# A change to a kernel

A Trainium2 kernel in raw Bass. Each change is traced through the code before it is run; then its result is given, and at the end why.

## The inputs

From the reference program:

~~~python
kernel_name = 'mk_xattn_ffn_d1_seqx_r2_65e051'
~~~

The reference program's inputs, by name, type and shape:

~~~text
x: float32 [32, 256, 512]
ctx_1024: float32 [32, 256, 512]
L0_xattn_Wt: float32 [256, 256]
L0_xattn_Wp: float32 [256, 256]
L0_xattn_Wg: float32 [256, 256]
L0_xattn_Wz: float32 [8, 32, 32]
L0_xattn_gamma: float32 [256]
L0_xattn_beta: float32 [256]
L0_ffn_w_gate: float32 [1408, 512]
L0_ffn_w_up: float32 [1408, 512]
L0_ffn_w_down: float32 [512, 1408]
~~~

## The kernel

This version passes the check below. Parts that the changes do not touch are left out, as marked.

~~~python
from contextlib import ExitStack
import concourse.bass as bass
from concourse import mybir
P = 128
F32 = mybir.dt.float32
F16 = mybir.dt.float16
F32R = mybir.dt.float32r
U32 = mybir.dt.uint32
ALU = mybir.AluOpType
ACT = mybir.ActivationFunctionType
AX_X = mybir.AxisListType.X
RMAX = bass.bass_isa.ReduceOp.max
BLK = 16
EPS = 1e-5
SCALE = 0.125
SIXTH = 1.0 / 6.0
TINY = 1e-12
EXPONENT = 0x7F800000
SNAP = 1.5 * 2.0 ** 22
SNAP_BELOW = 1.0 - 2.0 ** -22
XS = 2.0 ** 8
QS = 2.0 ** 10
def at_least(eng, sem, n):
    if isinstance(n, int) and n <= 0:
        return
    eng.wait_ge(sem, n)
def wait_apart(eng, always, sem, n):
    eng.wait_ge(always, 1)
    eng.wait_ge(sem, n)
def build(nc, x, ctx_in, Wt, Wp, Wg, Wz, gamma, beta, w_gate, w_up, w_down, out):
    NB, C, D = x.shape
    H = w_gate.shape[0]
    G = Wz.shape[0]
    CG = C // G
    HT = C // P
    NT = NB * HT
    KD = D // P
    KH = H // P
    GROUPS = 4
    GW = H // GROUPS
    XB, HB = D // BLK, H // BLK
    SETS = [(0, 4), (4, 4), (8, 3)]
    assert HT == 2 and KD == 4 and KH == 11 and GW <= 512 and GW % BLK == 0 and CG == 32
    WCOLS = KD * H
    WCH = WCOLS // H
    HALF = WCOLS // 2
    PARTS = ((0, 0), (0, 1), (1, 0))
    with ExitStack() as stack:
        def sb(name, shape, dt=F32):
            return stack.enter_context(nc.sbuf_tensor(name, shape, dt))
        def psum(name, shape, dt=F32):
            return stack.enter_context(nc.psum_tensor(name, shape, dt))
        def sem(name):
            return stack.enter_context(nc.semaphore(name))
        pairs = psum("pairs", [P, 2, 2, 512])
        tbank = psum("tbank", [P, 2, 4, P])
        obank = psum("obank", [P, D])
        ubank = psum("ubank", [P, D])
        ident = sb("ident", [P, P])
        minus_ident = sb("minus_ident", [P, P], F16)
        gmean = sb("gmean", [P, P])
        minus_half = sb("minus_half", [P, 2])
        eps_col = sb("eps_col", [P, 2])
        snap_minus = sb("snap_minus", [P, 1])
        gb = sb("gb", [P, 2, HT])
        early = sb("early", [P, 2 * GW + 2 * D])
        w_nat = early[:, 0:3 * HT * C].rearrange("p (n h c) -> p n h c", n=3, h=HT)
        wz_bd = sb("wz_bd", [P, HT, P])
        wzT = sb("wzT", [P, HT, P])
        wpT, wgT, wuT = ([sb(f"{n}_{part}", [P, HT, C], F32R) for part in ("hi", "lo")] for n in ("wpT", "wgT", "wuT"))
        w1 = [[sb(f"w_{n}_{part}", [P, KD, H], F16) for part in ("hi", "lo")] for n in ("gate", "up")]
        w2_parts = sb("w2_parts", [P, 2, KH, D], F16)
        w2 = [w2_parts[:, part] for part in range(2)]
        up_staged = w2_parts[:].rearrange("p a k n -> p (a k n)").bitcast(F32)
        raw = sb("raw", [P, 3, HALF])
        w_rinv = sb("w_rinv", [P, WCOLS // BLK])
        w_scale = [sb(f"w_scale{n}", [P, WCOLS // BLK]) for n in range(2)]
        w_max = sb("w_max", [P, 3, 2])
        w_pow = sb("w_pow", [P, 3, 2])
        w_unit = sb("w_unit", [P, 3])
# ... lines 81 to 106 left out
        xT = [[sb(f"xT{s}_{part}", [P, KD, P], F16) for part in ("hi", "lo")] for s in range(2)]
        silu = early[:, 0:2 * GW].rearrange("p (a b) -> p a b", a=2)
        h = sb("h", [P, H])
        hm = sb("hm", [P, H])
        hq = sb("hq", [P, H])
        h_amax = sb("h_amax", [P, HB])
        h_scale = sb("h_scale", [P, HB])
        h_rinv = sb("h_rinv", [P, HB])
        h_unit = sb("h_unit", [P, HB])
        h_row = sb("h_row", [P, 2])
        h_pow = sb("h_pow", [P, 2])
        o_unit = sb("o_unit", [P, 2])
        hT_parts = sb("hT_parts", [P, 2, KH, P], F16)
        hT = [hT_parts[:, part] for part in range(2)]
        o_sb = early[:, 2 * GW:].rearrange("p (a b) -> p a b", a=2)
        wy = (early[:, 0:H], h[:, :], hq[:, :])
        wm = (hm[:, :], hT_parts[:].rearrange("p a k n -> p (a k n)").bitcast(F32))
        consts_made = sem("consts_made")
        ident_made = sem("ident_made")
        diag_zeroed = sem("diag_zeroed")
        vectors_loaded = sem("vectors_loaded")
        attw_loaded = sem("attw_loaded")
        diag_loaded = sem("diag_loaded")
        raw_loaded = [sem(f"raw_loaded{f}") for f in range(6)]
        minus_made = sem("minus_made")
        attw_in_psum = sem("attw_in_psum")
        attw_copied = sem("attw_copied")
        w_amax_done = sem("w_amax_done")
        w_rowmax_done = sem("w_rowmax_done")
        w_allmax_done = sem("w_allmax_done")
        w_scale_done = sem("w_scale_done")
        w_rinv_done = sem("w_rinv_done")
        w_small = sem("w_small")
        w_unit_done = sem("w_unit_done")
        w_y_done = sem("w_y_done")
        w_exp_done = sem("w_exp_done")
        w_snap_done = sem("w_snap_done")
        w_t_done = sem("w_t_done")
        w_r_done = sem("w_r_done")
        w_q_done = sem("w_q_done")
        w_turned = sem("w_turned")
        w_hi_done = sem("w_hi_done")
# ... lines 149 to 168 left out
        pg_summed = sem("pg_summed")
# ... lines 170 to 225 left out
        def blocks(ap):
            return ap.rearrange("p (b e) -> p b e", e=BLK)
        def over_block(ap):
            n = ap.shape[1]
            return ap.unsqueeze(2).to_broadcast([P, n, BLK])
# ... lines 231 to 239 left out
                    for k0, nk in SETS:
                        cols = [r * H + (k0 + k) * P for k in range(nk)]
                        weight_sets.append((m, cols, r,
                                            [w2[part][:, k0:k0 + nk, r * P:(r + 1) * P] for part in range(2)]))
        sets_of_half = sum(1 for m, cols, *_ in weight_sets if m * WCOLS + cols[0] < HALF)
        def staged_half(f):
            return up_staged[:, (f - 2) * HALF:(f - 1) * HALF] if f in (2, 3) else raw[:, (0, 1, 0, 0, 2, 0)[f], :]
        def staged(m, col, width):
            return staged_half(2 * m + col // HALF)[:, col % HALF:col % HALF + width]
        def sets_of_chunk(n):
            return [(k, m, cols, dst) for k, (m, cols, chunk, dst) in enumerate(weight_sets) if WCH * m + chunk == n]
        PHASES = 3 * WCH + 1
        FINAL = sets_of_chunk(3 * WCH - 1)
        assert len(FINAL) == 3
        def rest_bank(k):
            return obank if k >= FINAL[0][0] else pairs[:, 1, k % 2, :]
        block = stack.enter_context(nc.Block())
        @block.sync
        def _(sp):
            def load_x(b):
                at_least(sp, q_norm, HT * b)
                at_least(sp, xc_ready, HT * b)
                sp.dma_start(x_in[:], x_dram[b]).then_inc(x_loaded, 16)
            def load_ctx(b):
                at_least(sp, c_ready, HT * b)
                at_least(sp, xc_ready, HT * b)
                sp.dma_start(c_in[:], c_dram[b]).then_inc(c_loaded, 16)
            def load_raw(f):
                m, n = divmod(f, 2)
                dst = staged_half(f)
                if m == 2:
                    sp.dma_start(dst.rearrange("p (r k) -> p r k", k=H),
                                 raw_dram[m][:, 2 * n:2 * n + 2, :]).then_inc(raw_loaded[f], 16)
                else:
                    r, rest = divmod(HALF, D)
                    whole = dst[:, 0:r * D] if n == 0 else dst[:, rest:]
                    part = dst[:, r * D:] if n == 0 else dst[:, 0:rest]
# ... lines 277 to 279 left out
            def store(j, s):
                sp.wait_ge(o_ready, j + 1)
                sp.dma_start(o_dram[j], o_sb[:, s, :]).then_inc(o_written[s], 16)
            load_x(0)
            with nc.allow_non_contiguous_dma("512 numbers"):
                for n, w in enumerate((gamma, beta)):
                    sp.dma_start(gb[:, n, :], w.rearrange("(h p) -> p h", p=P)).then_inc(vectors_loaded, 16)
            for f in range(5):
                load_raw(f)
# ... lines 289 to 292 left out
            def body(i):
                ahead = not isinstance(i, int) or i + 2 < NB
                for s in range(HT):
                    j = HT * i + s
                    if ahead and s == 0:
                        load_x(i + 2)
                    if ahead and s == 1:
                        load_ctx(i + 2)
                    if not isinstance(j, int) or j > 0:
                        store(j - 1, 1 - s)
# ... lines 303 to 311 left out
        def _(pe):
            def scores(t, s, pair):
                pe.wait_ge(q_ready, (t - s) + HT)
                for n, (wT, src, done) in enumerate(((wpT, q_parts, p_done), (wgT, c_parts, g_done),
                                                     (wuT, c_parts, u_done))):
                    if n == 1:
                        pe.wait_ge(c_ready, (t - s) + HT)
                    if n == 2:
                        at_least(pe, u_copied, t)
                        at_least(pe, w_ready, t)
                    dst = ubank[:, :] if n == 2 else pairs[:, pair, n, :]
                    for k in range(HT):
                        for wpart, part in PARTS:
                            mm = pe.matmul(dst, wT[wpart][:, k, s * P:(s + 1) * P], src[part][:, k, :],
                                           start=(k == 0 and wpart == 0 and part == 0), stop=(k == HT - 1 and wpart == 1))
                    mm.then_inc(done, 1)
            def group_means(t):
                pe.wait_ge(u_copied, t + 1)
                pe.wait_ge(pg_summed, t + 1)
                pe.wait_ge(rowst_ready, t + 1)
                pe.matmul(ubank[:, 0:3], gmean[:, :], rowst[:, :], start=True, stop=True).then_inc(grp_done, 1)
            def group_spread(t):
                pe.wait_ge(sq_steps, 2 * t + 2)
                pe.wait_ge(grp_copied, t + 1)
                pe.matmul(ubank[:, 4:5], gmean[:, :], att[:, 1:2], start=True, stop=True).then_inc(spread_done, 1)
            def turn_x(t, bank):
                pe.wait_ge(xq_ready, t + 1)
                for k in range(KD):
                    mm = pe.transpose(bank[:, k * P:(k + 1) * P], xq[:, k * P:(k + 1) * P], ident[:, :])
                mm.then_inc(x_turned, 1)
            def turn_h(j, r):
                pe.wait_ge(hq_ready, 3 * j + r + 1)
                k0, nk = SETS[r]
                for k in range(nk):
                    mm = pe.transpose(tbank[:, (r + 1) % 2, k, :], hq[:, (k0 + k) * P:(k0 + k + 1) * P], ident[:, :])
                mm.then_inc(h_turned, 1)
            def hidden(j, s, c):
                pair = (s + 1 + c) % 2
                for k in range(KD):
                    for part, wpart in PARTS:
                        for n in range(2):
                            mm = pe.matmul(pairs[:, pair, n, 0:GW], xT[s][part][:, k, :],
                                           w1[n][wpart][:, k, c * GW:(c + 1) * GW],
                                           start=(k == 0 and part == 0 and wpart == 0), stop=(k == KD - 1 and part == 1))
                mm.then_inc(gu_done, 1)
            def output(j):
                at_least(pe, o_ready, j)
                for r, (k0, nk) in enumerate(SETS):
                    pe.wait_ge(h_lo_done, 3 * j + r + 1)
                    for k in range(k0, k0 + nk):
                        for part, wpart in PARTS:
                            mm = pe.matmul(obank[:, :], hT[part][:, k, :], w2[wpart][:, k, :],
                                           start=(k == 0 and part == 0 and wpart == 0), stop=(k == KH - 1 and part == 1))
                mm.then_inc(o_done, 1)
            def turn_weights(weight_set):
                k, m, cols, _ = weight_set
                pe.wait_ge(w_q_done, WCH * m + weight_sets[k][2] + 1)
                at_least(pe, w_hi_done, k - 1)
                for c, col in enumerate(cols):
                    mm = pe.transpose(tbank[:, k % 2, c, :], staged(m, col, P), ident[:, :])
                mm.then_inc(w_turned, 1)
            def turn_weights_again(weight_set):
                k, m, cols, _ = weight_set
                at_least(pe, w_lo_done, k if weight_set in FINAL else k - 1)
                for c, col in enumerate(cols):
                    pe.matmul(rest_bank(k)[:, c * P:(c + 1) * P], staged(m, col, P), ident[:, :],
                              start=(c == 0), stop=False)
            def rest_of_weights(weight_set):
                k, _, cols, dst = weight_set
                pe.wait_ge(w_hi_done, k + 1)
                pe.matmul(rest_bank(k)[:, 0:len(cols) * P].rearrange("p (c n) -> p c n", n=P), minus_ident[:, :], dst[0],
                          start=False, stop=True).then_inc(w_rest_done, 1)
            pe.wait_ge(ident_made, 2)
            pe.wait_ge(attw_loaded, 48)
            for n in range(2):
                for k in range(HT):
                    for s in range(HT):
                        mm = pe.transpose(tbank[:, n, k * HT + s, :], w_nat[:, 1 + n, s, k * P:(k + 1) * P], ident[:, :])
                mm.then_inc(attw_in_psum, 1)
            pe.wait_ge(diag_loaded, 16 * G)
            for s in range(HT):
                mm = pe.transpose(obank[:, s * P:(s + 1) * P], wz_bd[:, s, :], ident[:, :])
            mm.then_inc(attw_in_psum, 1)
            pe.wait_ge(attw_copied, 3)
            pe.wait_ge(attw_split, 1)
            for k in range(HT):
                for s in range(HT):
                    mm = pe.matmul(tbank[:, 0, k * HT + s, :], w_nat[:, 0, s, k * P:(k + 1) * P], wzT[:, s, :],
                                   start=True, stop=True)
            mm.then_inc(attw_in_psum, 1)
            pe.wait_ge(attw_split, 3)
            pe.wait_ge(consts_made, 1)
            pe.wait_ge(minus_made, 1)
            for n in range(PHASES):
                sets = sets_of_chunk(n - 2)
                for one, before in zip(sets + [None], [None] + sets):
                    if one:
                        turn_weights(one)
                    if before:
                        rest_of_weights(before)
                    if one:
                        turn_weights_again(one)
                t, step = divmod(n - 1, 6)
                if step == 0 and 0 <= t < HT:
                    at_least(pe, pg_summed, t)
                    scores(t, t, 0)
                    group_means(t)
                if step == 1 and t < HT:
                    group_spread(t)
                if n == 7:
                    turn_x(0, obank)
            def body(i):
                more = not isinstance(i, int) or i + 1 < NB
                for s in range(HT):
                    j = HT * i + s
                    first = isinstance(j, int) and j == 0
                    if more:
                        at_least(pe, h_done, GROUPS * (j - 1) + 3)
                        if first:
                            pe.wait_ge(pg_summed, 2)
                        scores(j + 2, s, s)
                    pe.wait_ge(x_lo_done, j + 1)
                    if first:
                        pe.wait_ge(w_lo_done, FINAL[0][0])
                    for c in range(GROUPS):
                        if c == 1 and more:
                            pe.wait_ge(pg_summed, j + 3)
                        else:
                            at_least(pe, h_done, GROUPS * j + (c - 1 if c else 0))
                        hidden(j, s, c)
                        if first:
                            a, b, last = FINAL
                            for step, one in (((turn_weights, a), (turn_weights, b), (turn_weights_again, a)),
                                              ((rest_of_weights, a),),
                                              ((turn_weights, last), (turn_weights_again, b), (rest_of_weights, b)),
                                              ((turn_weights_again, last), (rest_of_weights, last)))[c]:
                                step(one)
                        if c > 0 and not first:
                            if c != 2:
                                at_least(pe, h_lo_done, 3 * (j - 1) + (c - 2 if c == 3 else 0))
                            turn_h(j - 1, c - 1)
                        if c == 1 and more:
                            group_means(j + 2)
                        if c == 2 and more:
                            group_spread(j + 2)
                    if not first:
# ... lines 458 to 473 left out
        def _(act):
            def copy_p(t, pair):
                act.wait_ge(p_done, t + 1)
                at_least(act, pg_summed, t)
                nc.scalar.copy(p_sb[:, :], pairs[:, pair, 0, :]).then_inc(p_copied, 1)
            def copy_u(t):
                act.wait_ge(u_done, t + 1)
                at_least(act, u_stats, t)
                at_least(act, v_ready, t)
                nc.scalar.copy(u_sb[:, :], ubank[:, :]).then_inc(u_copied, 1)
            def affine(t):
                act.wait_ge(aff_steps, 8 * t + 8)
                at_least(act, x1_ready, t)
                nc.scalar.activation(v_sb[:, :], u_sb[:, :], ACT.Identity, bias=att[:, 10:11],
                                     scale=att[:, 8:9]).then_inc(v_ready, 1)
            def split_hi(dst, bank, n, turned, count, done):
                act.wait_ge(turned, count)
                nc.scalar.copy(dst, tbank[:, bank, 0:n, :]).then_inc(done, 1)
            def ctx_hi(b):
                act.wait_ge(c_loaded, 16 * b + 16)
                at_least(act, u_done, HT * b)
                nc.scalar.copy(c_parts[0][:, :, :], c_in[:, :, :]).then_inc(c_hi_done, 1)
            def q_hi(b):
                act.wait_ge(q_norm, HT * b + HT)
                at_least(act, p_done, HT * b)
                nc.scalar.copy(q_parts[0][:, :, :], q[:, :, :]).then_inc(q_hi_done, 1)
            def snap(buf, exp_done, count, done):
                act.wait_ge(exp_done, count)
                nc.scalar.activation(buf, buf, ACT.Relu, bias=snap_minus[:, :], scale=SNAP).then_inc(done, 1)
            def weights_hi(weight_set):
                k, _, cols, dst = weight_set
                split_hi(dst[0], k % 2, len(cols), w_turned, k + 1, w_hi_done)
            def weights_lo(weight_set):
                k, _, cols, dst = weight_set
                act.wait_ge(w_rest_done, k + 1)
                nc.scalar.copy(dst[1], rest_bank(k)[:, 0:len(cols) * P].rearrange("p (c n) -> p c n",
                                                                                 n=P)).then_inc(w_lo_done, 1)
            act.wait_ge(diag_zeroed, 1)
            for g in range(G):
                r = (g % (P // CG)) * CG
                act.dma_start(wz_bd[r:r + CG, g // (P // CG), r:r + CG], Wz[g]).then_inc(diag_loaded, 16)
            for n, w in enumerate((Wt, Wp, Wg)):
                act.dma_start(w_nat[:, n], w.rearrange("(h p) c -> p h c", p=P)).then_inc(attw_loaded, 16)
            act.dma_start(c_in[:], c_dram[0]).then_inc(c_loaded, 16)
            act.wait_ge(ident_made, 2)
            nc.scalar.activation(minus_ident[:, :], ident[:, :], ACT.Identity, scale=-1.0).then_inc(minus_made, 1)
            for n, (dst, src) in enumerate(((wpT[0], tbank[:, 0]), (wgT[0], tbank[:, 1]), (wzT, obank), (wuT[0], tbank[:, 0]))):
                act.wait_ge(attw_in_psum, n + 1)
                nc.scalar.copy(dst[:, :, :].rearrange("p a b -> p (a b)"),
                               obank[:, 0:HT * P] if n == 2 else src.rearrange("p a b -> p (a b)")).then_inc(attw_copied, 1)
                if n == 1:
                    ctx_hi(0)
            q_hi(0)
            act.wait_ge(consts_made, 1)
            for n in range(PHASES):
                if n < 3 * WCH:
                    snap(wm[n % 2], w_exp_done, n + 1, w_snap_done)
                sets = sets_of_chunk(n - 2)
                for one, before in zip(sets + [None], [None] + sets):
                    if one:
                        weights_hi(one)
                    if before:
                        weights_lo(before)
                t, step = divmod(n - 1, 6)
                if 0 <= t < HT:
                    if step == 0:
                        copy_p(t, 0)
                        copy_u(t)
                    if step == 2:
                        affine(t)
                if n == 5:
                    snap(xm[:, :], x_exp_done, 1, x_snap_done)
                if n == 7:
                    act.wait_ge(x_turned, 1)
                    nc.scalar.copy(xT[0][0][:, :, :].rearrange("p k n -> p (k n)"), obank[:, :]).then_inc(x_hi_done, 1)
                    ctx_hi(1)
                if n == 9:
                    q_hi(1)
            def body(i):
                ahead = not isinstance(i, int) or i + 2 < NB
                more = not isinstance(i, int) or i + 1 < NB
                for s in range(HT):
                    j = HT * i + s
                    first = isinstance(j, int) and j == 0
                    if more:
                        copy_p(j + 2, s)
                    if not first:
                        snap(hm[:, :], h_exp_done, j, h_snap_done)
                    if more:
                        copy_u(j + 2)
                    if ahead and s == 1:
                        ctx_hi(i + 2)
                    for c in range(GROUPS):
                        act.wait_ge(gu_done, GROUPS * j + c + 1)
                        at_least(act, h_done, GROUPS * j + c - 1)
                        if first and c == 0:
                            act.wait_ge(w_q_done, 3 * WCH)
                        nc.scalar.activation(silu[:, c % 2, :], pairs[:, (s + 1 + c) % 2, 0, 0:GW], ACT.Silu,
                                             scale=w_unit[:, 0:1]).then_inc(silu_done, 1)
                        if first:
                            for one in (FINAL[0:2], (), FINAL[2:], ())[c]:
                                weights_hi(one)
                            for one in ((), FINAL[0:1], FINAL[1:2], FINAL[2:])[c]:
                                weights_lo(one)
                        if c == 0 and ahead and s == 1:
                            q_hi(i + 2)
                        if c > 0 and not first:
                            k0, nk = SETS[c - 1]
                            split_hi(hT[0][:, k0:k0 + nk, :], c % 2, nk, h_turned, 3 * (j - 1) + c, h_hi_done)
                        if c == 2 and (more or s == 0):
                            snap(xm[:, :], x_exp_done, j + 2, x_snap_done)
                        if c == 2 and more:
                            affine(j + 2)
                    if more or s == 0:
# ... lines 588 to 597 left out
        def _(dve):
            def to_y(y, src, rinv, done):
                nc.vector.scalar_tensor_tensor(out=blocks(y), in0=blocks(src), scalar=SNAP_BELOW, in1=over_block(rinv),
                                               op0=ALU.mult, op1=ALU.mult).then_inc(done, 1)
            def power(m, y, done):
                nc.vector.tensor_scalar(m.bitcast(U32), y.bitcast(U32), EXPONENT, None, ALU.bitwise_and).then_inc(done, 1)
            def snap_add(y, m, done):
                nc.vector.scalar_tensor_tensor(out=y, in0=m, scalar=SNAP, in1=y, op0=ALU.add, op1=ALU.add).then_inc(done, 1)
            def snap_back(y, m, done):
                nc.vector.scalar_tensor_tensor(out=y, in0=m, scalar=SNAP, in1=y, op0=ALU.add,
                                               op1=ALU.subtract).then_inc(done, 1)
            def to_q(q_out, y, scale, factor, done):
                nc.vector.scalar_tensor_tensor(out=blocks(q_out), in0=blocks(y), scalar=-factor, in1=over_block(scale),
                                               op0=ALU.mult, op1=ALU.mult).then_inc(done, 1)
            def block_max(dst, src, done):
                nc.vector.tensor_reduce(dst, blocks(src), AX_X, ALU.max, apply_absolute_value=True).then_inc(done, 1)
            def fp4_scale(dst, amax, done):
                nc.vector.tensor_scalar(dst, amax, SIXTH, TINY, ALU.mult, ALU.max).then_inc(done, 1)
            def split_lo(dst, hi, bank, n, hi_done, count, done):
                dve.wait_ge(hi_done, count)
                nc.vector.tensor_tensor(dst, tbank[:, bank, 0:n, :], hi, ALU.subtract).then_inc(done, 1)
            def ln1(b):
                dve.wait_ge(x_loaded, 16 * b + 16)
                for s in range(HT):
                    nc.vector.bn_stats(ln1_st[:, s, :], x_in[:, s, :]).then_inc(ln1_stats, 16 // HT)
                for s in range(HT):
                    wait_apart(dve, vectors_loaded, ln1_stats, 16 * b + 16)
                    nc.vector.bn_aggr(ln1_mv[:, s, :], ln1_st[:, s, :]).then_inc(ln1_mean, 1)
            def normalise1(b):
                dve.wait_ge(ln1_rstd, b + 1)
                at_least(dve, q_ready, HT * b)
                for s in range(HT):
                    nc.vector.tensor_scalar(q[:, s, :], x_in[:, s, :], ln1_mv[:, s, 0:1], ln1_rs[:, s, 1:2],
                                            ALU.subtract, ALU.mult).then_inc(q_norm, 1)
            def sum_pg(t, pair):
                at_least(dve, grp_done, t)
                at_least(dve, sq_steps, 2 * t)
                dve.wait_ge(p_copied, t + 1)
                dve.wait_ge(g_done, t + 1)
                nc.vector.scalar_tensor_tensor(out=p_sb[:, :], in0=pairs[:, pair, 1, :], scalar=1.0, in1=p_sb[:, :],
                                               op0=ALU.mult, op1=ALU.mult, accum_out=rowst[:, 0:1]).then_inc(pg_summed, 1)
            def u_moments(t):
                dve.wait_ge(u_copied, t + 1)
                nc.vector.bn_stats(u_st[:, :], u_sb[:, :]).then_inc(u_stats, 1)
            def u_mean(t):
                wait_apart(dve, vectors_loaded, u_stats, t + 1)
                nc.vector.bn_aggr(rowst[:, 1:3], u_st[:, :]).then_inc(rowst_ready, 1)
            def copy_group(t):
                dve.wait_ge(grp_done, t + 1)
                at_least(dve, aff_steps, 8 * t)
                nc.vector.tensor_copy(grp[:, :], ubank[:, 0:3]).then_inc(grp_copied, 1)
            def variance(t):
                dve.wait_ge(spread_done, t + 1)
                dve.wait_ge(aff_steps, 8 * t + 2)
                nc.vector.scalar_tensor_tensor(out=att[:, 11:12], in0=ubank[:, 4:5], scalar=grp[:, 2:3], in1=att[:, 3:4],
                                               op0=ALU.add, op1=ALU.mult).then_inc(w_ready, 1)
            def residual(t, s):
                dve.wait_ge(v_ready, t + 1)
                dve.wait_ge(xc_ready, t + 1)
                at_least(dve, o_ready, t - 3)
                nc.vector.tensor_tensor(x1[:, t % 4, :], v_sb[:, :], xc[:, s, :], ALU.add).then_inc(x1_ready, 1)
            def x1_moments(t):
                wait_apart(dve, vectors_loaded, x1_ready, t + 1)
                nc.vector.bn_stats(ln2_st[:, :], x1[:, t % 4, :]).then_inc(ln2_stats, 1)
            def x1_mean(t):
                wait_apart(dve, vectors_loaded, ln2_stats, t + 1)
                nc.vector.bn_aggr(ln2_mv[:, :], ln2_st[:, :]).then_inc(ln2_mean, 1)
            def normalise2(t):
                dve.wait_ge(ln2_rstd, t + 1)
                at_least(dve, xq_ready, t)
                nc.vector.tensor_scalar(xn[:, :], x1[:, t % 4, :], ln2_mv[:, 0:1], ln2_rs[:, 1:2],
                                        ALU.subtract, ALU.mult).then_inc(xn_ready, 1)
            def x_first(t):
                dve.wait_ge(xn_ready, t + 1)
                block_max(x_amax[:, :], xn[:, :], x_amax_done)
            def x_scales(t):
                dve.wait_ge(x_amax_done, t + 1)
                fp4_scale(x_scale[:, :], x_amax[:, :], x_scale_done)
                dve.wait_ge(x_scale_done, t + 1)
                nc.vector.reciprocal(x_rinv[:, :], x_scale[:, :]).then_inc(x_rinv_done, 1)
            def x_y(t):
                dve.wait_ge(x_rinv_done, t + 1)
                to_y(xn[:, :], xn[:, :], x_rinv[:, :], x_y_done)
            def x_power(t):
                dve.wait_ge(x_y_done, t + 1)
                power(xm[:, :], xn[:, :], x_exp_done)
            def x_finish(t):
                dve.wait_ge(x_snap_done, t + 1)
                snap_add(xn[:, :], xm[:, :], x_t_done)
                dve.wait_ge(x_t_done, t + 1)
                snap_back(xn[:, :], xm[:, :], x_r_done)
                dve.wait_ge(x_r_done, t + 1)
                at_least(dve, x_turned, t)
                to_q(xq[:, :], xn[:, :], x_scale[:, :], XS, xq_ready)
            def h_first(j):
                dve.wait_ge(h_done, GROUPS * j + GROUPS)
                block_max(h_amax[:, :], h[:, :], h_amax_done)
            def h_scales(j, s):
                dve.wait_ge(h_amax_done, j + 1)
                fp4_scale(h_scale[:, :], h_amax[:, :], h_scale_done)
                nc.vector.tensor_reduce(h_row[:, 0:1], h_amax[:, :], AX_X, ALU.max).then_inc(h_row_done, 1)
                dve.wait_ge(h_scale_done, j + 1)
                nc.vector.reciprocal(h_rinv[:, :], h_scale[:, :]).then_inc(h_rinv_done, 1)
                dve.wait_ge(h_row_done, j + 1)
                fp4_scale(h_row[:, 1:2], h_row[:, 0:1], h_rowscale_done)
            def h_units(j, s):
                dve.wait_ge(h_rowscale_done, j + 1)
                power(h_pow[:, 0:1], h_row[:, 1:2], h_pow_done)
                dve.wait_ge(h_pow_done, j + 1)
                nc.vector.reciprocal(h_pow[:, 1:2], h_pow[:, 0:1]).then_inc(h_inv_done, 1)
                nc.vector.tensor_scalar(o_unit[:, s:s + 1], h_pow[:, 0:1], w_unit[:, 2:3], None,
                                        ALU.mult).then_inc(o_unit_done, 1)
                dve.wait_ge(h_inv_done, j + 1)
                nc.vector.tensor_scalar(h_unit[:, :], h_scale[:, :], h_pow[:, 1:2], QS, ALU.mult,
                                        ALU.mult).then_inc(h_unit_done, 1)
            def h_y(j):
                dve.wait_ge(h_rinv_done, j + 1)
                to_y(h[:, :], h[:, :], h_rinv[:, :], h_y_done)
            def h_power(j):
                dve.wait_ge(h_y_done, j + 1)
                power(hm[:, :], h[:, :], h_exp_done)
            def h_snap_add(j):
                dve.wait_ge(h_snap_done, j + 1)
                snap_add(h[:, :], hm[:, :], h_t_done)
            def h_snap_back(j):
                dve.wait_ge(h_t_done, j + 1)
                snap_back(h[:, :], hm[:, :], h_r_done)
            def h_finish(j):
                dve.wait_ge(h_r_done, j + 1)
                dve.wait_ge(h_unit_done, j + 1)
                for r, (k0, nk) in enumerate(SETS):
                    at_least(dve, h_turned, 3 * (j - 1) + r + 1)
                    a, b = k0 * P, (k0 + nk) * P
                    to_q(hq[:, a:b], h[:, a:b], h_unit[:, a // BLK:b // BLK], 1.0, hq_ready)
            def gated(j, s, c):
                dve.wait_ge(silu_done, GROUPS * j + c + 1)
                if c == 0 and isinstance(j, int) and j == 0:
                    dve.wait_ge(w_q_done, 3 * WCH)
                if c == 0:
                    at_least(dve, hq_ready, 3 * j)
                nc.vector.scalar_tensor_tensor(out=h[:, c * GW:(c + 1) * GW], in0=pairs[:, (s + 1 + c) % 2, 1, 0:GW],
                                               scalar=w_unit[:, 1:2], in1=silu[:, c % 2, :], op0=ALU.mult,
                                               op1=ALU.mult).then_inc(h_done, 1)
            def emit(j, s, written):
                dve.wait_ge(o_done, j + 1)
                dve.wait_ge(o_unit_done, j + 1)
                at_least(dve, o_written[s], written)
                nc.vector.scalar_tensor_tensor(out=o_sb[:, s, :], in0=obank[:, :], scalar=o_unit[:, s:s + 1],
                                               in1=x1[:, (j + 4) % 4, :], op0=ALU.mult, op1=ALU.add).then_inc(o_ready, 1)
            def weight_scales(m):
                at_least(dve, w_y_done, WCH * m)
                at_least(dve, w_q_done, WCH * (m - 1))
                for n in range(WCH):
                    if n % 2 == 0:
                        f = 2 * m + n // 2
                        dve.wait_ge(raw_loaded[f], 16 if m == 2 else 32)
                    block_max(w_rinv[:, n * HB:(n + 1) * HB], staged(m, n * H, H), w_amax_done)
                dve.wait_ge(w_amax_done, WCH * m + WCH)
                fp4_scale(w_scale[m % 2][:, :], w_rinv[:, :], w_scale_done)
                dve.wait_ge(w_scale_done, m + 1)
                nc.vector.tensor_reduce(w_max[:, m, 0:1], w_scale[m % 2][:, :], AX_X, ALU.max).then_inc(w_rowmax_done, 1)
                nc.vector.reciprocal(w_rinv[:, :], w_scale[m % 2][:, :]).then_inc(w_rinv_done, 1)
                dve.wait_ge(w_rinv_done, m + 1)
            def weight_unit(m):
                dve.wait_ge(w_allmax_done, m + 1)
                power(w_pow[:, m, 0:1], w_max[:, m, 1:2], w_small)
                dve.wait_ge(w_small, 3 * m + 1)
                nc.vector.reciprocal(w_pow[:, m, 1:2], w_pow[:, m, 0:1]).then_inc(w_small, 1)
                nc.vector.tensor_scalar(w_unit[:, m:m + 1], w_pow[:, m, 0:1], 1.0 / (QS * (QS if m == 2 else XS)), None,
                                        ALU.mult).then_inc(w_unit_done, 1)
                dve.wait_ge(w_small, 3 * m + 2)
                nc.vector.tensor_scalar(w_scale[m % 2][:, :], w_scale[m % 2][:, :], w_pow[:, m, 1:2], -QS, ALU.mult,
                                        ALU.mult).then_inc(w_small, 1)
            def weight_start(n):
                m, c = divmod(n, WCH)
                at_least(dve, w_q_done, n - 2)
                at_least(dve, w_r_done, n - 1)
                if n == 0:
                    dve.wait_ge(attw_in_psum, 4)
                to_y(wy[n % 3], staged(m, c * H, H), w_rinv[:, c * HB:(c + 1) * HB], w_y_done)
                dve.wait_ge(w_y_done, n + 1)
                power(wm[n % 2], wy[n % 3], w_exp_done)
            def weight_finish(n):
                y, mm = wy[n % 3], wm[n % 2]
                dve.wait_ge(w_snap_done, n + 1)
                snap_add(y, mm, w_t_done)
                dve.wait_ge(w_t_done, n + 1)
                snap_back(y, mm, w_r_done)
            dve.wait_ge(vectors_loaded, 32)
            ln1(0)
            normalise1(0)
            weight_scales(0)
            for n, (parts, count) in enumerate(((wpT, 1), (wgT, 2), (wuT, 4))):
                dve.wait_ge(attw_copied, count)
                nc.vector.tensor_tensor(parts[1][:, :, :].rearrange("p a b -> p (a b)"),
                                        tbank[:, n % 2].rearrange("p a b -> p (a b)"),
                                        parts[0][:, :, :].bitcast(F32).rearrange("p a b -> p (a b)"),
                                        ALU.subtract).then_inc(attw_split, 1)
            for n in range(PHASES):
                if n < 3 * WCH:
                    weight_start(n)
                if 1 <= n <= 3 * WCH:
                    weight_finish(n - 1)
                if n % WCH == 0 and n < 3 * WCH:
                    weight_unit(n // WCH)
                t, step = divmod(n - 1, 6)
                if n == 6:
                    x_finish(0)
                if n == 8:
                    dve.wait_ge(x_hi_done, 1)
                    nc.vector.tensor_tensor(xT[0][1][:, :, :].rearrange("p k n -> p (k n)"), obank[:, :],
                                            xT[0][0][:, :, :].rearrange("p k n -> p (k n)"),
                                            ALU.subtract).then_inc(x_lo_done, 1)
                    ln1(1)
                if n == 9:
                    normalise1(1)
                if 0 <= t < HT:
                    if step == 0:
                        sum_pg(t, 0)
                        u_moments(t)
                        u_mean(t)
                    if step == 1:
                        copy_group(t)
                    if step == 2:
                        variance(t)
                    if step == 3:
                        residual(t, t)
                        x1_moments(t)
# ... lines 826 to 907 left out
        def _(pool):
            nc.gpsimd.memset(wz_bd[:], 0.0).then_inc(diag_zeroed, 1)
            nc.gpsimd.memset(ident[:], 0.0).then_inc(ident_made, 1)
            pool.wait_ge(ident_made, 1)
# ... lines 912 to 922 left out
            pool.wait_ge(consts_made, 1)
            pool.wait_ge(vectors_loaded, 32)
            def inverse_root(dst, var_eps, n, count, eps_done, done):
                pool.wait_ge(eps_done, count)
                nc.gpsimd.tensor_tensor(dst, var_eps, minus_half[:, 0:n], ALU.pow).then_inc(done, 1)
            def ln1(b):
                pool.wait_ge(ln1_mean, HT * b + HT)
                nc.gpsimd.tensor_tensor(ln1_rs[:, :, 0], ln1_mv[:, :, 1], eps_col[:, :], ALU.add).then_inc(ln1_eps, 1)
                at_least(pool, q_norm, HT * b)
                inverse_root(ln1_rs[:, :, 1], ln1_rs[:, :, 0], HT, b + 1, ln1_eps, ln1_rstd)
            def add_ctx(b):
                pool.wait_ge(x_loaded, 16 * b + 16)
                pool.wait_ge(c_loaded, 16 * b + 16)
                at_least(pool, x1_ready, HT * b)
                for s in range(HT):
                    nc.gpsimd.tensor_tensor(xc[:, s, :], x_in[:, s, :], c_in[:, s, :], ALU.add).then_inc(xc_ready, 1)
            def ctx_lo(b):
                pool.wait_ge(c_hi_done, b + 1)
                for s in range(HT):
                    nc.gpsimd.tensor_tensor(c_parts[1][:, s, :], c_in[:, s, :], c_parts[0][:, s, :].bitcast(F32),
                                            ALU.subtract).then_inc(c_ready, 1)
            def q_lo(b):
                pool.wait_ge(q_hi_done, b + 1)
                for s in range(HT):
                    nc.gpsimd.tensor_tensor(q_parts[1][:, s, :], q[:, s, :], q_parts[0][:, s, :].bitcast(F32),
                                            ALU.subtract).then_inc(q_ready, 1)
            def columns(t, s):
                pool.wait_ge(grp_copied, t + 1)
                at_least(pool, w_ready, t)
                at_least(pool, v_ready, t)
                nc.gpsimd.tensor_tensor(att[:, 0:1], rowst[:, 1:2], grp[:, 1:2], ALU.subtract).then_inc(sq_steps, 1)
                nc.gpsimd.tensor_scalar(att[:, 2:3], grp[:, 0:1], SCALE * CG, None, ALU.mult).then_inc(aff_steps, 1)
                pool.wait_ge(sq_steps, 2 * t + 1)
                nc.gpsimd.tensor_tensor(att[:, 1:2], att[:, 0:1], att[:, 0:1], ALU.mult).then_inc(sq_steps, 1)
                pool.wait_ge(aff_steps, 8 * t + 1)
                nc.gpsimd.tensor_tensor(att[:, 3:4], att[:, 2:3], att[:, 2:3], ALU.mult).then_inc(aff_steps, 1)
                nc.gpsimd.tensor_tensor(att[:, 4:5], att[:, 2:3], gb[:, 0, s:s + 1], ALU.mult).then_inc(aff_steps, 1)
# ... lines 960 to 970 left out
            def root2(t):
                pool.wait_ge(ln2_mean, t + 1)
                nc.gpsimd.tensor_tensor(ln2_rs[:, 0:1], ln2_mv[:, 1:2], eps_col[:, 0:1], ALU.add).then_inc(ln2_eps, 1)
                inverse_root(ln2_rs[:, 1:2], ln2_rs[:, 0:1], 1, t + 1, ln2_eps, ln2_rstd)
            def all_max(m):
                pool.wait_ge(w_rowmax_done, m + 1)
                nc.gpsimd.partition_all_reduce(w_max[:, m, 1:2], w_max[:, m, 0:1], P, RMAX).then_inc(w_allmax_done, 1)
            def weight_q(n):
                m, c = divmod(n, WCH)
                pool.wait_ge(w_small, 3 * m + 3)
                pool.wait_ge(w_r_done, n + 1)
                nc.gpsimd.tensor_tensor(staged(m, c * H, H).rearrange("p (b e) -> p b e", e=BLK),
                                        wy[n % 3].rearrange("p (b e) -> p b e", e=BLK),
                                        over_block(w_scale[m % 2][:, c * HB:(c + 1) * HB]),
                                        ALU.mult).then_inc(w_q_done, 1)
            ln1(0)
            ctx_lo(0)
            q_lo(0)
            for n in range(PHASES):
                if n % WCH == 0 and n < 3 * WCH:
                    all_max(n // WCH)
                if n >= 1:
                    weight_q(n - 1)
                t, step = divmod(n - 1, 6)
                if n == 1:
                    add_ctx(0)
                if n == 9:
                    ctx_lo(1)
                    ln1(1)
                if 0 <= t < HT:
                    if step == 1:
                        columns(t, t)
                    if step == 2:
                        columns_affine(t, t)
                    if step == 3:
                        root2(t)
                if n == 10:
                    q_lo(1)
                if n == 11:
                    add_ctx(1)
            def body(i):
                ahead = not isinstance(i, int) or i + 2 < NB
                for s in range(HT):
                    t = HT * i + s + 2
# ... lines 1015 to 1028 left out
_INS = ["x", "ctx_1024", "L0_xattn_Wt", "L0_xattn_Wp", "L0_xattn_Wg", "L0_xattn_Wz", "L0_xattn_gamma",
        "L0_xattn_beta", "L0_ffn_w_gate", "L0_ffn_w_up", "L0_ffn_w_down"]
def kernel(**inputs):
# ... lines 1032 to 1037 left out
    for name in _INS:
        a = _np.ascontiguousarray(inputs[name])
        arrays[f"in_{name}"] = a
        args.append(nc.dram_tensor(f"in_{name}", a.shape, _mybir.dt.from_np(a.dtype), kind="ExternalInput").ap())
    out = nc.dram_tensor("out_0", arrays["in_x"].shape, _mybir.dt.float32, kind="ExternalOutput").ap()
# ... lines 1043 to 1046 left out
~~~

## The check

Each version is built for the chip and then run in the instruction-level simulator with its race detector on. The run must end, and the outputs must be finite and agree with the reference within bounds. A version can fail by a data race, a semaphore race, a deadlock, NaN or inf, wrong values, a read of memory that it has not written, or a refusal by the build. The simulator fills memory that was never written with NaN and refuses most reads of bytes that still belong to an earlier tile.

## Change 1, to the kernel above

~~~diff
--- before.py
+++ after.py
@@ -65,6 +65,7 @@
         gb = sb("gb", [P, 2, HT])
         early = sb("early", [P, 2 * GW + 2 * D])
         w_nat = early[:, 0:3 * HT * C].rearrange("p (n h c) -> p n h c", n=3, h=HT)
+        wz_nat = early[:, 3 * HT * C:3 * HT * C + HT * CG].rearrange("p (h c) -> p h c", h=HT)
         wz_bd = sb("wz_bd", [P, HT, P])
         wzT = sb("wzT", [P, HT, P])
         wpT, wgT, wuT = ([sb(f"{n}_{part}", [P, HT, C], F32R) for part in ("hi", "lo")] for n in ("wpT", "wgT", "wuT"))
@@ -119,14 +120,14 @@
         hT_parts = sb("hT_parts", [P, 2, KH, P], F16)
         hT = [hT_parts[:, part] for part in range(2)]
         o_sb = early[:, 2 * GW:].rearrange("p (a b) -> p a b", a=2)
-        wy = (early[:, 0:H], h[:, :], hq[:, :])
+        wy = (h[:, :], early[:, 0:H], hq[:, :])
         wm = (hm[:, :], hT_parts[:].rearrange("p a k n -> p (a k n)").bitcast(F32))
         consts_made = sem("consts_made")
         ident_made = sem("ident_made")
         diag_zeroed = sem("diag_zeroed")
         vectors_loaded = sem("vectors_loaded")
         attw_loaded = sem("attw_loaded")
-        diag_loaded = sem("diag_loaded")
+        diag_made = sem("diag_made")
         raw_loaded = [sem(f"raw_loaded{f}") for f in range(6)]
         minus_made = sem("minus_made")
         attw_in_psum = sem("attw_in_psum")
@@ -249,6 +250,7 @@
         def sets_of_chunk(n):
             return [(k, m, cols, dst) for k, (m, cols, chunk, dst) in enumerate(weight_sets) if WCH * m + chunk == n]
         PHASES = 3 * WCH + 1
+        SCORES_OF = {1: 0, 7: 1, PHASES - 1: 2}
         FINAL = sets_of_chunk(3 * WCH - 1)
         assert len(FINAL) == 3
         def rest_bank(k):
@@ -382,13 +384,13 @@
                 pe.matmul(rest_bank(k)[:, 0:len(cols) * P].rearrange("p (c n) -> p c n", n=P), minus_ident[:, :], dst[0],
                           start=False, stop=True).then_inc(w_rest_done, 1)
             pe.wait_ge(ident_made, 2)
-            pe.wait_ge(attw_loaded, 48)
+            pe.wait_ge(attw_loaded, 64)
             for n in range(2):
                 for k in range(HT):
                     for s in range(HT):
                         mm = pe.transpose(tbank[:, n, k * HT + s, :], w_nat[:, 1 + n, s, k * P:(k + 1) * P], ident[:, :])
                 mm.then_inc(attw_in_psum, 1)
-            pe.wait_ge(diag_loaded, 16 * G)
+            pe.wait_ge(diag_made, P // CG)
             for s in range(HT):
                 mm = pe.transpose(obank[:, s * P:(s + 1) * P], wz_bd[:, s, :], ident[:, :])
             mm.then_inc(attw_in_psum, 1)
@@ -403,6 +405,10 @@
             pe.wait_ge(consts_made, 1)
             pe.wait_ge(minus_made, 1)
             for n in range(PHASES):
+                t, step = divmod(n - 1, 6)
+                if n in SCORES_OF:
+                    at_least(pe, pg_summed, SCORES_OF[n])
+                    scores(SCORES_OF[n], SCORES_OF[n] % HT, 0)
                 sets = sets_of_chunk(n - 2)
                 for one, before in zip(sets + [None], [None] + sets):
                     if one:
@@ -411,10 +417,7 @@
                         rest_of_weights(before)
                     if one:
                         turn_weights_again(one)
-                t, step = divmod(n - 1, 6)
                 if step == 0 and 0 <= t < HT:
-                    at_least(pe, pg_summed, t)
-                    scores(t, t, 0)
                     group_means(t)
                 if step == 1 and t < HT:
                     group_spread(t)
@@ -427,9 +430,8 @@
                     first = isinstance(j, int) and j == 0
                     if more:
                         at_least(pe, h_done, GROUPS * (j - 1) + 3)
-                        if first:
-                            pe.wait_ge(pg_summed, 2)
-                        scores(j + 2, s, s)
+                        if not first:
+                            scores(j + 2, s, s)
                     pe.wait_ge(x_lo_done, j + 1)
                     if first:
                         pe.wait_ge(w_lo_done, FINAL[0][0])
@@ -508,12 +510,9 @@
                 act.wait_ge(w_rest_done, k + 1)
                 nc.scalar.copy(dst[1], rest_bank(k)[:, 0:len(cols) * P].rearrange("p (c n) -> p c n",
                                                                                  n=P)).then_inc(w_lo_done, 1)
-            act.wait_ge(diag_zeroed, 1)
-            for g in range(G):
-                r = (g % (P // CG)) * CG
-                act.dma_start(wz_bd[r:r + CG, g // (P // CG), r:r + CG], Wz[g]).then_inc(diag_loaded, 16)
             for n, w in enumerate((Wt, Wp, Wg)):
                 act.dma_start(w_nat[:, n], w.rearrange("(h p) c -> p h c", p=P)).then_inc(attw_loaded, 16)
+            act.dma_start(wz_nat, Wz.rearrange("(h g) o c -> (g o) h c", h=HT)).then_inc(attw_loaded, 16)
             act.dma_start(c_in[:], c_dram[0]).then_inc(c_loaded, 16)
             act.wait_ge(ident_made, 2)
             nc.scalar.activation(minus_ident[:, :], ident[:, :], ACT.Identity, scale=-1.0).then_inc(minus_made, 1)
@@ -528,19 +527,18 @@
             for n in range(PHASES):
                 if n < 3 * WCH:
                     snap(wm[n % 2], w_exp_done, n + 1, w_snap_done)
+                t, step = divmod(n - 1, 6)
+                if n in SCORES_OF:
+                    copy_p(SCORES_OF[n], 0)
+                    copy_u(SCORES_OF[n])
                 sets = sets_of_chunk(n - 2)
                 for one, before in zip(sets + [None], [None] + sets):
                     if one:
                         weights_hi(one)
                     if before:
                         weights_lo(before)
-                t, step = divmod(n - 1, 6)
-                if 0 <= t < HT:
-                    if step == 0:
-                        copy_p(t, 0)
-                        copy_u(t)
-                    if step == 2:
-                        affine(t)
+                if step == 2 and 0 <= t < HT:
+                    affine(t)
                 if n == 5:
                     snap(xm[:, :], x_exp_done, 1, x_snap_done)
                 if n == 7:
@@ -555,11 +553,11 @@
                 for s in range(HT):
                     j = HT * i + s
                     first = isinstance(j, int) and j == 0
-                    if more:
+                    if more and not first:
                         copy_p(j + 2, s)
                     if not first:
                         snap(hm[:, :], h_exp_done, j, h_snap_done)
-                    if more:
+                    if more and not first:
                         copy_u(j + 2)
                     if ahead and s == 1:
                         ctx_hi(i + 2)
@@ -768,38 +766,46 @@
                 dve.wait_ge(w_small, 3 * m + 2)
                 nc.vector.tensor_scalar(w_scale[m % 2][:, :], w_scale[m % 2][:, :], w_pow[:, m, 1:2], -QS, ALU.mult,
                                         ALU.mult).then_inc(w_small, 1)
-            def weight_start(n):
+            def weight_steps(n):
                 m, c = divmod(n, WCH)
-                at_least(dve, w_q_done, n - 2)
-                at_least(dve, w_r_done, n - 1)
-                if n == 0:
-                    dve.wait_ge(attw_in_psum, 4)
-                to_y(wy[n % 3], staged(m, c * H, H), w_rinv[:, c * HB:(c + 1) * HB], w_y_done)
-                dve.wait_ge(w_y_done, n + 1)
-                power(wm[n % 2], wy[n % 3], w_exp_done)
-            def weight_finish(n):
-                y, mm = wy[n % 3], wm[n % 2]
-                dve.wait_ge(w_snap_done, n + 1)
-                snap_add(y, mm, w_t_done)
-                dve.wait_ge(w_t_done, n + 1)
-                snap_back(y, mm, w_r_done)
-            dve.wait_ge(vectors_loaded, 32)
-            ln1(0)
-            normalise1(0)
-            weight_scales(0)
-            for n, (parts, count) in enumerate(((wpT, 1), (wgT, 2), (wuT, 4))):
+                start, finish = n < 3 * WCH, n > 0
+                if start:
+                    at_least(dve, w_q_done, n - 2)
+                    if n == 1:
+                        dve.wait_ge(attw_in_psum, 4)
+                    to_y(wy[n % 3], staged(m, c * H, H), w_rinv[:, c * HB:(c + 1) * HB], w_y_done)
+                if finish:
+                    dve.wait_ge(w_snap_done, n)
+                    snap_add(wy[(n - 1) % 3], wm[(n - 1) % 2], w_t_done)
+                if start:
+                    dve.wait_ge(w_y_done, n + 1)
+                    at_least(dve, w_r_done, n - 1)
+                    power(wm[n % 2], wy[n % 3], w_exp_done)
+                if finish:
+                    dve.wait_ge(w_t_done, n)
+                    snap_back(wy[(n - 1) % 3], wm[(n - 1) % 2], w_r_done)
+            def attention_lo(n, parts, count):
                 dve.wait_ge(attw_copied, count)
                 nc.vector.tensor_tensor(parts[1][:, :, :].rearrange("p a b -> p (a b)"),
                                         tbank[:, n % 2].rearrange("p a b -> p (a b)"),
                                         parts[0][:, :, :].bitcast(F32).rearrange("p a b -> p (a b)"),
                                         ALU.subtract).then_inc(attw_split, 1)
+            dve.wait_ge(vectors_loaded, 32)
+            ln1(0)
+            normalise1(0)
+            dve.wait_ge(diag_zeroed, 1)
+            dve.wait_ge(attw_loaded, 64)
+            for r in range(0, P, CG):
+                nc.vector.tensor_copy(wz_bd[r:r + CG, :, r:r + CG], wz_nat[r:r + CG]).then_inc(diag_made, 1)
+            weight_scales(0)
+            attention_lo(0, wpT, 1)
+            attention_lo(1, wgT, 2)
             for n in range(PHASES):
-                if n < 3 * WCH:
-                    weight_start(n)
-                if 1 <= n <= 3 * WCH:
-                    weight_finish(n - 1)
+                weight_steps(n)
                 if n % WCH == 0 and n < 3 * WCH:
                     weight_unit(n // WCH)
+                if n == 0:
+                    attention_lo(2, wuT, 4)
                 t, step = divmod(n - 1, 6)
                 if n == 6:
                     x_finish(0)
@@ -989,6 +995,8 @@
             for n in range(PHASES):
                 if n % WCH == 0 and n < 3 * WCH:
                     all_max(n // WCH)
+                if n == 9:
+                    ln1(1)
                 if n >= 1:
                     weight_q(n - 1)
                 t, step = divmod(n - 1, 6)
@@ -996,7 +1004,6 @@
                     add_ctx(0)
                 if n == 9:
                     ctx_lo(1)
-                    ln1(1)
                 if 0 <= t < HT:
                     if step == 1:
                         columns(t, t)
~~~

### Trace

1. Hunks in order.
 - `wz_nat`: new view of `early`, columns 1536..1599, since `3*HT*C` = 3*2*256 = 1536 and `HT*CG` = 64.
 - `wy` rotates: slot 0 is `h`, slot 1 is `early[:, 0:H]`, slot 2 stays `hq`. `diag_loaded` becomes `diag_made`.
 - `SCORES_OF = {1: 0, 7: 1, 12: 2}`, with `PHASES` = 3*4+1 = 13.
 - PE: waits `attw_loaded` 64 and `diag_made` 4. Scores move to the head of their phase; scores(2) leaves body(0) for phase 12.
 - ACT: the per-group DMAs and the wait on `diag_zeroed` go, one DMA into `wz_nat` comes. `copy_p`/`copy_u` move with the scores.
 - DVE: four copies build `wz_bd`; `weight_steps` interleaves start and finish; `attention_lo(2, ...)` moves behind phase 0.
 - Pool: `ln1(1)` moves before `weight_q(8)`.

2. Does `wz_nat` fit and match the old layout? `early` has 2*352 + 2*512 = 1728 columns, and 1600 is within it. With G = 8 and HT = 2, "(h g) o c -> (g o) h c" puts Wz[g] at partition (g%4)*32+o, block g//4. The copy `wz_bd[r:r + CG, :, r:r + CG]` from `wz_nat[r:r + CG]` moves shape [32, 2, 32]. The old DMA wrote `wz_bd[r:r + CG, g // (P // CG), r:r + CG]`, so the values coincide. In the source g and o are adjacent with g's stride equal to 32 rows of o, so they merge. Both sides of each copy start on the same partition, 0, 32, 64 or 96, with one tensor input.

3. Are the bytes written before they are read? Four ACT DMAs each add 16 to `attw_loaded`, and DVE and PE wait only for the total 64, so no partial count is relied on. DVE also waits `diag_zeroed` for Pool's memset. PE waits `diag_made` 4, four increments from one engine. The removed ACT wait guarded only the removed DMAs into `wz_bd`; the remaining ACT DMAs go to `w_nat`, `wz_nat` and `c_in`.

4. Can the startup cycle? DVE does ln1(0) and normalise1(0) (Pool's root needs only constants, vectors and `ln1_mean`), then the copies, weight_scales(0), and attention_lo(0) and (1). PE's fourth attention group waits `attw_copied` 3 and `attw_split` 1; ACT's copies 1..3 need PE groups 1..3, and the third needs `diag_made`, which comes earlier on DVE. DVE then runs weight_steps(0) and weight_unit(0), which waits `w_allmax_done` 1. Pool reaches all_max(0) after ctx_lo(0) and q_lo(0), which need ACT's q_hi(0), which sits behind the fourth copy, which needs only `attw_split` 1. attention_lo(2) needs `attw_copied` 4 and makes split 3, which PE awaits before its phases. No cycle. The fourth group overwrites `tbank[:, 0]` only after its ACT reader and DVE reader have finished; attention_lo(1) may then still read `tbank[:, 1]`, a different bank.

5. Does the `wy` rotation overwrite `w_nat` too soon? Chunk 0 goes to `h`, so needs no wait. Chunk 1 writes `early[:, 0:1408]`, guarded by `if n == 1: dve.wait_ge(attw_in_psum, 4)`: PE has finished its reads of `w_nat`. `wz_nat` at 1536 lies outside that range, and its later overwriter is `emit`, long after the copies.

6. weight_steps by hand.
 - n=0: to_y into `h`, wait `w_y_done` 1, power into `wm[0]`.
 - n=1: to_y into `early`; wait `w_snap_done` 1; snap_add on `h`; wait `w_y_done` 2; power into `wm[1]`; wait `w_t_done` 1; snap_back on `h`.
 - n=2: to_y into `hq`, snap_add on `early`, then `w_r_done` 1 before power into `wm[0]`, so snap_back(0) has read it.
 - n=3: `w_q_done` 1 protects `h`, since weight_q(0) is its last reader.
 - n=7: `w_q_done` 5 protects `early` (chunk 4), and `w_r_done` 6 protects `wm[1]` (chunk 5).
 - n=12: finish only, `w_snap_done` 12; ACT snaps phases 0..11 and gives exactly 12.
 The Trainium skill warns that the Vector engine's drain does not make a same-engine read-after-write safe; every such pair here has its semaphore: `w_y_done` before power, `w_snap_done` (behind power) before snap_add, `w_t_done` before snap_back.

7. Does interleaving deadlock with ACT? power(n) now follows `w_snap_done` n, made by ACT at the head of phase n-1 from `w_exp_done` n, which DVE issued in its previous step. ACT's snap(n) is later. The dependency points backwards only.

8. Do body writers meet the new slots? `silu` overlays `early`, now last used by chunk 10; ACT waits `w_q_done` 12 at first c == 0. `gated` writes `h` after the same count. Both cover the new last users.

9. scores(1) at the head of phase 7: it waits `pg_summed` 1, `u_copied` 1 and `w_ready` 1, made by DVE and ACT at phases 1 to 3. It writes pair 0 and `ubank`, while weight rests use `pairs[:, 1, k % 2, :]`. ACT performs copy_p(1) and copy_u(1) before phase 7's weights, in PE's order. group_means(1) still follows with its waits.

10. scores(2, 0, 0) in phase 12 waits `pg_summed` 2, `q_ready` (2-0)+2 = 4, `c_ready` 4, `u_copied` 2 and `w_ready` 2. Pair 0 is then free: `pg_summed` 2 follows copy_p(1) and DVE's read. `ubank` is free: `w_ready` 2 comes from variance(1) at n=9, after copy_group(1). Producers: ctx_lo(1) in Pool phase 9, q_lo(1) in phase 10. q_lo needs ACT q_hi(1) at n=9, which needs normalise1(1) at DVE n=9, which needs Pool ln1(1) at n=9, which needs DVE ln1(1) at n=8. Pool's root2(1), ahead of q_lo(1), needs `ln2_mean` 2; x1_mean's call is left out, but DVE steps 10 and 11 need only `w_q_done` 9 and snaps of ACT phases 9 and 10, none depending on PE phase 12.

11. Does Pool's earlier ln1(1) stall? It waits `ln1_mean` 4 from DVE n=8. DVE n=8 uses `w_q_done` 6 and all_max(2), issued by Pool at phase 8, and `x_hi_done` from ACT n=7. None needs weight_q(8).

12. ACT phase 12: copy_p(2) needs `p_done` 3 and `pg_summed` 2; copy_u(2) needs `u_done` 3, `u_stats` 2 and `v_ready` 2, the last from affine(1) at n=9. `p_sb` and `u_sb` have no earlier reader left. In body(0), j=0 skips both copies and the scores together, so counts stay aligned: j=1 does t=3 on pair 1 after `h_done` 3. hidden(0, 0, 0) uses pair 1; hidden for c=1 on pair 0 waits `pg_summed` 3. The removed `pg_summed` 2 wait reappears as the `at_least` in phase 12.

13. Parts of DVE's prologue and of body are left out; printed waits order all moved accesses. The riskiest new access is chunk 1's write of `early` over `w_nat`, closed by the `attw_in_psum` 4 wait at n == 1; next is scores(2) on `ubank`, closed by `w_ready` 2. No fault was found, so the forecast is a pass.

Verdict before the run: it passes the check (chance of passing: 87 in 100).

### Result

The version passed the check.

## Why change 1 passed

A near version deadlocked:

~~~text
DeadlockException: Deadlock detected!
simulate(): machine quiescent with 42 timeline(s) still parked — deadlock:
  core 0 I-2342: parked on SemWait { wait: SyncWait { sync_type: semaphore, id: 178, ant_name: Some("gu_done"), wait_mode: sem_ge_imm, wait_value: Some(2), wait_reg: None }, receive_overhead_ns: 8 }
  core 0 I-2949: parked on SemWait { wait: SyncWait { sync_type: semaphore, id: 148, ant_name: Some("p_copied"), wait_mode: sem_ge_imm, wait_value: Some(3), wait_reg: None }, receive_overhead_ns: 11 }
[cut]
~~~

From that version to this one:

~~~diff
--- before.py
+++ after.py
@@ -251,4 +251,5 @@
             return [(k, m, cols, dst) for k, (m, cols, chunk, dst) in enumerate(weight_sets) if WCH * m + chunk == n]
         PHASES = 3 * WCH + 1
+        SCORES_OF = {1: 0, 7: 1, PHASES - 1: 2}
         FINAL = sets_of_chunk(3 * WCH - 1)
         assert len(FINAL) == 3
@@ -406,7 +407,7 @@
             for n in range(PHASES):
                 t, step = divmod(n - 1, 6)
-                if step == 0 and 0 <= t <= HT:
-                    at_least(pe, pg_summed, t)
-                    scores(t, t % HT, 0)
+                if n in SCORES_OF:
+                    at_least(pe, pg_summed, SCORES_OF[n])
+                    scores(SCORES_OF[n], SCORES_OF[n] % HT, 0)
                 sets = sets_of_chunk(n - 2)
                 for one, before in zip(sets + [None], [None] + sets):
@@ -528,7 +529,7 @@
                     snap(wm[n % 2], w_exp_done, n + 1, w_snap_done)
                 t, step = divmod(n - 1, 6)
-                if step == 0 and 0 <= t <= HT:
-                    copy_p(t, 0)
-                    copy_u(t)
+                if n in SCORES_OF:
+                    copy_p(SCORES_OF[n], 0)
+                    copy_u(SCORES_OF[n])
                 sets = sets_of_chunk(n - 2)
                 for one, before in zip(sets + [None], [None] + sets):
~~~

`scores(2)`, `copy_p(2)` and `copy_u(2)` leave the first body trip, where the guards `if not first:` and `if more and not first:` drop them. They must be issued exactly once before that trip. `SCORES_OF = {1: 0, 7: 1, PHASES - 1: 2}` does so: `PHASES` is 13, so the last key is 12, the last value of `range(PHASES)`.

The near version used `step == 0 and 0 <= t <= HT`. With `t, step = divmod(n - 1, 6)`, step 0 falls at n = 1, 7 and 13, and 13 is never reached. Neither PE nor ACT therefore issued the t = 2 work. The message shows this: I-2949 waits for `p_copied` 3, the count `sum_pg(2)` asks for, while only `copy_p(0)` and `copy_p(1)` ran. I-2342 waits for `gu_done` 2: PE likely stands before `hidden(0, 0, 1)` at `pe.wait_ge(pg_summed, j + 3)`, that is 3, which only `sum_pg(2)` can supply.

In the passing version phase 12 has its inputs: `pg_summed` 2, `q_ready` 4, `c_ready` 4, `u_copied` 2 and `w_ready` 2, none needing PE's phase 12. The original kernel was protected by `scores(j + 2, s, s)` and both copies inside body. The deciding rule comes from the code: a wait is met only if its increment is issued.

The trace in hindsight. The forecast was right. Steps 10 and 12 decided it: they place `scores(2, 0, 0)` and both ACT copies in phase 12 and match them to the skipped j = 0 work, with counts 4, 4, 2 and 2 that recount correctly. One word is too strong: step 10 says that DVE steps 10 and 11 "need only" `w_q_done` 9 and two snaps, but at n = 10 DVE also runs `residual(1, 1)`, which waits for `v_ready` 2 and `xc_ready` 2. ACT's `affine(1)` at n = 9 and Pool's `add_ctx(0)` at n = 1 supply these, so the conclusion of step 10 stands. Step 10 rested on the unprinted call of x1_mean, and step 13 on unprinted parts of the DVE prologue and body. The pass settles the doubt of step 10 about a cycle through `ln2_mean`, for the simulator only; a chip run is not run.

To carry over. When work moves from a later loop into an earlier one under a phase test, list the trip numbers that meet the test against the loop's range, and check that each skipped instance is issued exactly once on every engine that had a part in it.
